# Second-layer row normalisation shared between the Vector and Scalar engines, TensorE warm-up matmuls at the layer boundary, and a reordered GpSimd unit

A Trainium2 kernel in raw Bass, reviewed for correctness before it was run.

## The reference

~~~python
import numpy as np
import jax
import jax.numpy as jnp
def _softmax(x, axis=-1):
    return jax.nn.softmax(x, axis=axis)
def _gelu(x):
    return jax.nn.gelu(x, approximate=True)
def _silu(x):
    return jax.nn.silu(x)
def _sigmoid(x):
    return jax.nn.sigmoid(x)
def _layernorm(x, axis=-1, eps=1e-5):
    m = jnp.mean(x, axis=axis, keepdims=True)
    v = jnp.var(x, axis=axis, keepdims=True)
    return (x - m) / jnp.sqrt(v + eps)
def _scatter_add(tgt, idx, src, axis=0):
    return tgt.at[idx].add(src)
def _segment_sum(src, seg, n):
    return jax.ops.segment_sum(src, seg, n)
kernel_name = 'mk_adj_resnorm_d2_adj_256_ec004c'
def setup_inputs(seed: int = 0):
    np.random.seed(seed)
    _w = jnp.asarray
    def _rec_inputs():
        import jax
        import jax.numpy as jnp
        _gk = jax.random.key(seed)
        x = -0.0002928 + 1 * jax.random.normal(jax.random.fold_in(_gk, 1), (8, 2048, 256), jnp.float32)
        _a = jax.random.bernoulli(jax.random.fold_in(_gk, 2), 0.00390625, (8, 2048, 2048))
        _a = jnp.logical_or(_a, jnp.eye(2048, dtype=bool))
        adj = _a.astype(jnp.int32)
        return x, adj
    x, adj = _rec_inputs()
    def _L0_gnn_setup():
        import jax, jax.numpy as jnp
        import numpy as np
        NEG_INF = -9000000000000000.0
        ALPHA = 0.2
        key = jax.random.key(seed)
        k1, k2, k3, k4 = jax.random.split(key, 4)
        B, N, C_IN, C_OUT, H = (8, 2048, 256, 256, 4)
        node_feats = jax.random.normal(k1, (B, N, C_IN), dtype=jnp.float32)
        adj_matrix = jax.random.randint(k2, (B, N, N), 0, 2, dtype=jnp.int32)
        eye = jnp.eye(N, dtype=jnp.int32)[None]
        adj_matrix = jnp.maximum(adj_matrix, eye)
        W = jax.random.normal(k3, (C_OUT, C_IN), dtype=jnp.float32) * (1.414 / np.sqrt(C_IN))
        b = jnp.zeros((C_OUT,), dtype=jnp.float32)
        a = jax.random.normal(k4, (H, 2 * (C_OUT // H)), dtype=jnp.float32) * 0.1
        return {'node_feats': node_feats, 'adj_matrix': adj_matrix, 'W': W, 'b': b, 'a': a}
    _L0_gnn_all = _L0_gnn_setup()
    _L0_gnn_in = {k: v for k, v in _L0_gnn_all.items() if k in ('W', 'b', 'a', )}
    del _L0_gnn_all
    def _L1_gnn_setup():
        import jax, jax.numpy as jnp
        import numpy as np
        NEG_INF = -1000000000.0
        LRELU_ALPHA = 0.2
        key = jax.random.key(seed)
        k1, k2, k3, k4, k5 = jax.random.split(key, 5)
        B, N, Din, H, F = (8, 1024, 256, 4, 64)
        X = jax.random.normal(k1, (B, N, Din), dtype=jnp.float32)
        A = jax.random.randint(k2, (B, N, N), 0, 2).astype(jnp.int32)
        W = jax.random.normal(k3, (Din, H * F), dtype=jnp.float32) * np.sqrt(2.0 / (Din + H * F))
        a_src = jax.random.normal(k4, (H, F), dtype=jnp.float32) * np.sqrt(2.0 / (1 + F))
        a_dst = jax.random.normal(k5, (H, F), dtype=jnp.float32) * np.sqrt(2.0 / (1 + F))
        return {'X': X, 'A': A, 'W': W, 'a_src': a_src, 'a_dst': a_dst}
    _L1_gnn_all = _L1_gnn_setup()
    _L1_gnn_in = {k: v for k, v in _L1_gnn_all.items() if k in ('W', 'a_src', 'a_dst', )}
    del _L1_gnn_all
    return {
        "x": x,
        "adj": adj,
        "L0_gnn_W": _L0_gnn_in["W"],
        "L0_gnn_b": _L0_gnn_in["b"],
        "L0_gnn_a": _L0_gnn_in["a"],
        "L1_gnn_W": _L1_gnn_in["W"],
        "L1_gnn_a_src": _L1_gnn_in["a_src"],
        "L1_gnn_a_dst": _L1_gnn_in["a_dst"],
    }
def reference(x, adj, L0_gnn_W, L0_gnn_b, L0_gnn_a, L1_gnn_W, L1_gnn_a_src, L1_gnn_a_dst):
    import jax
    import jax.numpy as jnp
    def _L0_gnn_ref(node_feats, adj_matrix, W, b, a):
        import jax, jax.numpy as jnp
        import numpy as np
        NEG_INF = -9000000000000000.0
        ALPHA = 0.2
        B, N, _ = node_feats.shape
        H, two_c = a.shape
        c = two_c // 2
        f = (jnp.einsum('bni,oi->bno', node_feats, W) + b).reshape(B, N, H, c)
        a_src, a_dst = (a[:, :c], a[:, c:])
        s_src = jnp.einsum('bnhc,hc->bnh', f, a_src)
        s_dst = jnp.einsum('bnhc,hc->bnh', f, a_dst)
        logits = jax.nn.leaky_relu(s_src[:, :, None, :] + s_dst[:, None, :, :], ALPHA)
        logits = jnp.where(adj_matrix[..., None] == 1, logits, NEG_INF)
        probs = jax.nn.softmax(logits, axis=2)
        out = jnp.einsum('bijh,bjhc->bihc', probs, f)
        return out.reshape(B, N, H * c)
    def _L1_gnn_ref(X, A, W, a_src, a_dst):
        import jax, jax.numpy as jnp
        import numpy as np
        NEG_INF = -1000000000.0
        LRELU_ALPHA = 0.2
        B, N, _ = X.shape
        H, F = a_src.shape
        Wh = (X @ W).reshape(B, N, H, F)
        e_src = jnp.einsum('bnhf,hf->bnh', Wh, a_src)
        e_dst = jnp.einsum('bjhf,hf->bjh', Wh, a_dst)
        e = jax.nn.leaky_relu(e_src[:, :, None, :] + e_dst[:, None, :, :], LRELU_ALPHA)
        mask = (A > 0)[..., None]
        e = jnp.where(mask, e, NEG_INF)
        alpha = jax.nn.softmax(e, axis=2)
        Hout = jnp.einsum('bijh,bjhf->bihf', alpha, Wh)
        Hout = jax.nn.elu(Hout)
        return Hout.reshape(B, N, H * F)
    x = _layernorm(x + _L0_gnn_ref(x, adj, L0_gnn_W, L0_gnn_b, L0_gnn_a), axis=-1)
    x = _layernorm(x + _L1_gnn_ref(x, adj, L1_gnn_W, L1_gnn_a_src, L1_gnn_a_dst), axis=-1)
    return x
_drawn_inputs = setup_inputs
def setup_inputs(seed=0):
    import zlib
    import numpy as np
    out = dict(_drawn_inputs(seed))
    spreads = {'L0_gnn_b': (0.0, 0.1)}
    factors = {}
    for name, (base, spread) in spreads.items():
        noise = np.random.default_rng([zlib.crc32(name.encode()), seed]).standard_normal(out[name].shape)
        drawn = base * np.exp(spread * noise) if base else spread * noise
        out[name] = jnp.asarray(drawn.astype(out[name].dtype))
    for name, factor in factors.items():
        out[name] = (out[name] * factor).astype(out[name].dtype)
    return out
~~~

## The kernel before

This version passed the check below.

Parts that the change does not touch are left out, as marked.

~~~python
from contextlib import ExitStack
import concourse.bass as bass
from concourse import mybir
F32 = mybir.dt.float32
F16 = mybir.dt.float16
I16 = mybir.dt.int16
I32 = mybir.dt.int32
ALU = mybir.AluOpType
ACT = mybir.ActivationFunctionType
AX = mybir.AxisListType
RMAX = bass.bass_isa.ReduceOp.max
P = 128
SLOPE = 0.2
SCALE = 2048.0
EPS = 1e-5
def gat_kernel(nc, x, adj, w0, b0, a0, w1, a1_src, a1_dst, out):
    B, N, D = x.shape
    H = a0.shape[0]
    C = D // H
    T = N // P
    K = D // P
    HALF = N // 2
    TI = HALF // P
    CE = C + 1
    R = 2 * CE
    LAYERS = 2
    UL = 2 * H
    UNITS = LAYERS * UL
    TP = T // 2
    PAIRS = UNITS * TP
    RING = 6
    LAG = 2
    RS = 2
    CH = 2 * TI
    CHB = 2 * CH
    GROUPS = T // 2
    PER_BANK = 512 // R
    EX = D + 2 * H
    EARLY = H
    ctx = ExitStack()
    with ctx:
        def sb(name, shape, dt=F32):
            return ctx.enter_context(nc.sbuf_tensor(name, shape, dt))
        def sem(name):
            return ctx.enter_context(nc.semaphore(name))
        stage = sb("stage", [P, RS, N // 2], I32)
        M = sb("M", [P, T, N], F16)
        X = sb("X", [P, T, D])
        xin = sb("xin", [P, 2, 2, D])
        XT = sb("XT", [P, 2, K, 2 * P])
        F = sb("F", [P, T, H, CE])
        V = sb("V", [P, H, T, 4, CE], F16)
        GL = sb("GL", [P, 2 * RING, HALF], F16)
# ... lines 54 to 59 left out
        E = sb("E", [P, LAYERS, 4, H, T])
# ... lines 61 to 70 left out
        sq = sb("sq", [P, TI])
        rs = sb("rs", [P, TI])
        nt = sb("nt", [P, TI])
        idh = sb("idh", [P, P], F16)
        idf = sb("idf", [P, P])
        Wx = sb("Wx", [P, LAYERS, K, EX])
# ... lines 77 to 82 left out
            .rearrange("p (t c) -> p t c", c=CE)
        bank = [ctx.enter_context(nc.psum_tensor(f"bank{i}", [P, 512], F32)) for i in range(8)]
        def acc(r):
            return bank[r // PER_BANK][:, (r % PER_BANK) * R:(r % PER_BANK + 1) * R]
        EVAC = [(0, 1), (1, 2), (2, 3), (3, 6)]
        PARTS = len(EVAC)
        s = {n: sem(n) for n in (
            "ident_ready w_dma wt_done wt_copied wa_done wa_copied const_ready "
            "xA_dma xB_dma out_dma stage0_dma stage1_dma xin0_dma xin1_dma mask_transposed mask_ready "
            "x_transposed xT_ready tiles_normed projected f_ready pmax_ready dmax_ready s_transposed sT_ready "
            "rows_dma sB0_dma sB1_dma expo_ready exp_ready factors_ready v_ready v0_ready "
            "z_ready g_ready g_used l_ready pair_done evacuated ev_read c2_ready recip_ready "
            "y_ready yneg_ready yexp_ready x_updated var_ready sqrt_ready norm_ready "
            "dve_step pool_step dve_waited pool_waited").split()}
        x_dma = [s["xA_dma"], s["xB_dma"]]
        stage_dma = [s["stage0_dma"], s["stage1_dma"]]
        sB_dma = [s["sB0_dma"], s["sB1_dma"]]
        xin_dma = [s["xin0_dma"], s["xin1_dma"]]
        s_rows = [nc.dram_tensor(f"s_rows{l}", [H, N], F32, kind="Internal").ap() for l in range(LAYERS)]
        assert 2 * H * T == P
        x_v = x.rearrange("b (t p) c -> b p t c", p=P)
        out_v = out.rearrange("b (t p) c -> b p t c", p=P)
        adj_v = adj.rearrange("b (t p) j -> b p t j", p=P)
        def unit(u):
            return u // UL, (u % UL) // H, u % H
        def first(v):
            return isinstance(v, int) and v <= 0
        short = next(n for n in range(RING) if (PAIRS - n * (RING - 1)) % RING == 0)
        full = (PAIRS - short * (RING - 1)) // RING
        before = full // 2
        SLOT = [i for n in range(full + short)
                for i in range(RING - 1 if before <= n < before + short else RING)]
        assert len(SLOT) == PAIRS
        def slot_before(pair):
            return next(q for q in range(pair - 1, pair - PAIRS, -1) if SLOT[q % PAIRS] == SLOT[pair])
        PAIR_STEPS = [[("G", p)] + ([("L", p - LAG)] if p >= LAG else []) for p in range(TP)]
        PAIR_STEPS[-1] += [("L", p) for p in range(TP - LAG, TP)]
        MASK_AT = {(c // H, 3 * (c % H) + 4): CH + c for c in range(CH)}
# ... lines 121 to 133 left out
        ROW_DMAS = 1 + 2 * H
        EARLY_G = 3
        ACT_LAG = 8
        EVAC_AT = 7
# ... lines 138 to 153 left out
        with nc.Block() as block:
            @block.sync
            def _(sp):
# ... lines 157 to 199 left out
                def loads(b, units, nxt, prev=None):
                    for k in range(units[0] * T, units[-1] * T + T):
                        u, j = k // T, k % T
                        c = MASK_AT.get((u, j))
                        if c is not None and c >= CH:
                            load_chunk(c, b, b * CHB + c)
                        elif c is not None and nxt is not None:
                            load_chunk(c, nxt, nxt * CHB + c)
                        if k in PREP0_AT and nxt is not None:
                            kind, g = PREP0_AT[k]
                            if kind == "T":
                                load_group(g, nxt)
                        if k == ROWS0_AT and nxt is not None:
                            rows0(nxt)
                        if k == (UNITS - 1) * T + 12:
                            sp.wait_ge(s["norm_ready"], b * 3 + 2)
                            sp.dma_start(out_v[b, :, 0:TI, :], X[:, 0:TI, :]).then_inc(s["out_dma"], 16)
                        if k == T // 2 and prev is not None:
                            sp.wait_ge(s["out_dma"], prev * 32 + 16)
                            sp.dma_start(X[:, 0:TI, :], x_v[b, :, 0:TI, :]).then_inc(x_dma[0], 16)
                        if k in (ROWS1_AT, UL * T):
                            rows1(b, int(k == UL * T))
                loads(0, range(0, EARLY), 1)
                if B > 1:
                    with sp.Fori(0, B - 1) as b:
                        loads(b, range(EARLY, UNITS), b + 1)
                        loads(b + 1, range(0, EARLY), None, b)
                        sp.wait_ge(s["norm_ready"], b * 3 + 3)
                        sp.dma_start(out_v[b, :, TI:T, :], X[:, TI:T, :]).then_inc(s["out_dma"], 16)
                        sp.wait_ge(s["out_dma"], b * 32 + 32)
# ... lines 230 to 232 left out
            def _(pe):
                pe.wait_ge(s["ident_ready"], 4)
                pe.wait_ge(s["w_dma"], 16 * (3 * K + 1 + LAYERS * 2 * H))
                for l in range(LAYERS):
                    src = Wo if l == 0 else Wx
                    for a in range(K):
                        for c in range(K):
                            last = pe.transpose(bank[l][:, (c * K + a) * P:(c * K + a + 1) * P],
                                                src[:, l, a, c * P:(c + 1) * P], idf[:, :])
                    last.then_inc(s["wt_done"], 1)
                pe.wait_ge(s["wt_copied"], 3)
                for l in range(LAYERS):
# ... lines 245 to 249 left out
                for o in range(K):
                    last = pe.matmul(bank[2][:, 64:64 + 2 * H], bwide[:, o, :], amat[:, 0, o, :],
                                     start=o == 0, stop=o == K - 1)
                last.then_inc(s["wa_done"], 1)
                def mask_chunk(c, c_all, bk, use):
                    pe.wait_ge(stage_dma[c % RS], 16 * use)
                    for q in range(TI):
                        last = pe.transpose(bank[bk][:, q * P // 2:(q + 1) * P // 2].bitcast(F16),
                                            stage[:, c % RS, q * P:(q + 1) * P].bitcast(F16)[:, ::2],
                                            idh[:, :])
                    last.then_inc(s["mask_transposed"], 1)
                def transpose_group(n, l, g, bk):
                    for c in range(K):
                        for t in range(2):
                            src = xin[:, g % 2, t, :] if l == 0 else X[:, 2 * g + t, :]
                            last = pe.transpose(bank[bk][:, (c * 2 + t) * P:(c * 2 + t + 1) * P],
                                                src[:, c * P:(c + 1) * P], idf[:, :])
                    last.then_inc(s["x_transposed"], 1)
                def project(n, l, t, bk):
                    pe.wait_ge(s["xT_ready"], n * GROUPS + t // 2 + 1)
                    for c in range(K):
                        last = pe.matmul(bank[bk][:, 0:EX], XT[:, t // 2 % 2, c, t % 2 * P:(t % 2 + 1) * P],
                                         Wx[:, l, c, :], start=c == 0, stop=c == K - 1)
                    last.then_inc(s["projected"], 1)
                def transpose_s(n, l, bk, tiles=T):
                    pe.wait_ge(s["f_ready"], n * T + tiles)
# ... lines 276 to 303 left out
                def bank_free(b, nxt, job):
                    kind, m, k = job
                    if kind == "M":
                        pe.wait_ge(s["mask_ready"], (b if m >= CH else nxt) * CHB + m + 1)
                        return
                    n = b * LAYERS + 1 if k in PREP1_AT else nxt * LAYERS
# ... lines 310 to 313 left out
                    else:
                        pe.wait_ge(s["sT_ready"], 3 * b + 2 if k in PREP1_AT else 3 * nxt + 1)
                def side_jobs(b, nxt, k):
                    u, j = k // T, k % T
                    c = MASK_AT.get((u, j))
                    if c is not None and (c >= CH or nxt is not None):
# ... lines 320 to 322 left out
                        c_all = (b if c >= CH else nxt) * CHB + c
                        mask_chunk(c, c_all, bk, (b if c >= CH else nxt) * (CHB // RS) + c // RS + 1)
                    prep = prep_plan(k)
                    if prep is None or (prep[0] == 0 and nxt is None):
                        return
                    l, (kind, m) = prep
                    n = b * LAYERS + 1 if l else nxt * LAYERS
                    bk, before = JOB_BANK[k, kind, m]
                    if before and (before[0] != "M" or before[1] >= CH or nxt is not None):
                        bank_free(b, nxt, before)
                    if kind == "T":
                        if l == 0:
                            pe.wait_ge(xin_dma[m % 2], 16 * (nxt * (GROUPS // 2) + m // 2 + 1))
                        elif m == 0:
                            pe.wait_ge(s["norm_ready"], b * 3 + 1)
                        transpose_group(n, l, m, bk)
                    elif kind == "P":
                        project(n, l, m, bk)
                    else:
                        transpose_s(n, l, bk, TI if l else T)
                def work(b, units, nxt):
                    for u in units:
                        l, half, h = unit(u)
                        n = b * LAYERS + l
                        if u == UL:
                            pe.wait_ge(s["evacuated"], PARTS * (b * UNITS + u))
                            prepare_at_once(b, 1, range(GROUPS // 2, GROUPS))
                            pe.wait_ge(s["sT_ready"], 3 * b + 3)
                            pe.wait_ge(s["v0_ready"], b + 1)
                        if half == 0 and u != UL:
                            pe.wait_ge(s["v_ready"], n * H + h + 1)
                        for jp in range(TP):
                            for kind, p in PAIR_STEPS[jp]:
                                q = "GL".index(kind)
                                pair = u * TP + p
                                if u == UL and (kind, p) == ("L", 0):
                                    pe.wait_ge(s["v_ready"], n * H + 1)
                                pe.wait_ge(s["l_ready" if q else "g_ready"], b * PAIRS + pair + 1)
                                for j in (2 * p, 2 * p + 1):
                                    for i in range(TI):
                                        r = q * TI + i
                                        for n_ev, (b0_, _) in enumerate(EVAC):
                                            if j == 0 and r == b0_ * PER_BANK and not first(b * UNITS + u):
                                                pe.wait_ge(s["evacuated"], PARTS * (b * UNITS + u - 1) + n_ev + 1)
                                        last = pe.matmul(
                                            acc(r), GL[:, SLOT[pair] * 2 + j % 2, i * P:(i + 1) * P],
                                            V[:, h, j, 2 * q:2 * q + 2, :].rearrange("p q c -> p (q c)"),
                                            start=(j == 0 and r % PER_BANK == 0), stop=j == T - 1,
                                            skip_group_check=True)
                                last.then_inc(s["pair_done" if q else "g_used"], 1)
                            for jj in range(2):
                                side_jobs(b, nxt, u * T + 2 * jp + jj)
# ... lines 375 to 382 left out
            def _(act):
# ... lines 384 to 395 left out
                def copy_sT(count, bk):
                    act.wait_ge(s["s_transposed"], count)
                    act.activation(sT[:, :], bank[bk][0:H * T, 0:P], ACT.Copy).then_inc(s["sT_ready"], 1)
                def factors(n, l):
                    act.wait_ge(s["expo_ready"], n + 1)
# ... lines 401 to 410 left out
                def evacuate(b, u):
                    act.wait_ge(s["pair_done"], (b * UNITS + u + 1) * TP)
                    if not first(b * UNITS + u):
                        act.wait_ge(s["ev_read"], b * UNITS + u)
                    if u == UL:
                        act.wait_ge(s["v0_ready"], b + 1)
                    for banks in EVAC:
                        for i in range(*banks):
                            m = min(PER_BANK, 2 * TI - PER_BANK * i)
                            last = act.activation(
                                ev[:, i * PER_BANK:i * PER_BANK + m, :, :].rearrange("p r q c -> p (r q c)"),
                                bank[i][:, 0:m * R], ACT.Copy)
                        last.then_inc(s["evacuated"], 1)
                def elu_exp(b, u):
                    count = b * UL + u % UL + 1
                    act.wait_ge(s["y_ready"], count)
                    act.activation(ye[:, :, :], y[:, :, :], ACT.Relu, scale=-1.0).then_inc(s["yneg_ready"], 1)
                    act.wait_ge(s["yneg_ready"], count)
                    act.activation(ye[:, :, :], ye[:, :, :], ACT.Exp, scale=-1.0).then_inc(s["yexp_ready"], 1)
                def norm_sqrt(b, l, half):
                    act.wait_ge(s["var_ready"], b * 4 + l * 2 + half + 1)
                    act.activation(sq[:, :], ve[:, :], ACT.Sqrt).then_inc(s["sqrt_ready"], 1)
                def store(b, half):
                    act.wait_ge(s["norm_ready"], b * 3 + half + 2)
                    act.dma_start(out_v[b, :, half * TI:(half + 1) * TI, :], X[:, half * TI:(half + 1) * TI, :])\
                        .then_inc(s["out_dma"], 16)
                for g in range(GROUPS):
                    copy_xT(0, g, g % 2)
                copy_sT(1, 4)
                factors(0, 0)
                spread_s(0, 0)
                def work(b, units, nxt, prev):
                    for u in units:
                        l, half, h = unit(u)
                        ul = u % UL
                        if u == UL:
                            copy_sT(3 * b + 2, JOB_BANK[S1_AT, "S", 0][0])
                            spread_s(b, u)
                            evacuate(b, u - 1)
                        act.wait_ge(sB_dma[u % 2], 16 * (b * (UNITS // 2) + u // 2 + 1))
                        for j in range(T):
                            if u == UL and j == 2 * EARLY_G:
                                norm_sqrt(b, 0, 1)
                                for g in range(GROUPS // 2, GROUPS):
# ... lines 455 to 463 left out
                            if j % 2:
                                ins.then_inc(s["z_ready"], 1)
                            if j == 1 and ul + 1 < UL and u != UL:
                                spread_s(b, u + 1)
                            if u == UNITS - 1 and j == 6 and nxt is not None:
                                factors(nxt * LAYERS, 0)
                            if j == EVAC_AT and ul > 0:
                                evacuate(b, u - 1)
                            if j == EVAC_AT and u == 0 and prev is not None:
                                evacuate(prev, UNITS - 1)
                            if j == 13 and l == 1 and ul >= 2:
                                elu_exp(b, u - 2)
                            if j == 13 and u in (0, 1) and prev is not None:
                                elu_exp(prev, UNITS - 2 + u)
                            if j == 1 and u == 6:
                                norm_sqrt(b, 0, 0)
                            if j == 5 and u == UNITS - 1:
                                norm_sqrt(b, 1, 0)
                            if j == 5 and u == 3 and prev is not None:
                                norm_sqrt(prev, 1, 1)
                            prep = prep_plan(u * T + j - ACT_LAG)
                            if prep is not None and (prep[0] == 1 or nxt is not None):
                                k = u * T + j - ACT_LAG
                                n = b * LAYERS + 1 if prep[0] else nxt * LAYERS
                                bk = JOB_BANK[k, *prep[1]][0]
                                if prep[1][0] == "T":
                                    copy_xT(n, prep[1][1], bk)
                                elif prep[1][0] == "S" and prep[0] == 0:
                                    copy_sT(3 * nxt + 1, bk)
                            if u == UNITS - 1 and j == 14 and nxt is not None:
                                spread_s(nxt, 0)
                work(0, range(0, EARLY), 1, None)
                if B > 1:
                    with act.Fori(0, B - 1) as b:
                        work(b, range(EARLY, UNITS), b + 1, None)
                        work(b + 1, range(0, EARLY), None, b)
                work(B - 1, range(EARLY, UNITS), None, None)
                evacuate(B - 1, UNITS - 1)
                elu_exp(B - 1, UNITS - 2)
                elu_exp(B - 1, UNITS - 1)
                norm_sqrt(B - 1, 1, 1)
                store(B - 1, 1)
                act.wait_ge(s["out_dma"], 32 * B)
            @block.gpsimd
            def _(pool):
                pool.memset(idh[:, :], 0.0).then_inc(s["ident_ready"], 1)
                pool.memset(idf[:, :], 0.0).then_inc(s["ident_ready"], 1)
                pool.wait_ge(s["ident_ready"], 2)
                for m in (idh, idf):
                    pool.affine_select(out=m[:, :], in_=m[:, :], compare_op=ALU.not_equal, fill=1.0, base=0,
                                       pattern=[[-1, P]], channel_multiplier=1).then_inc(s["ident_ready"], 1)
                pool.memset(amat[:, :, :, :], 0.0).then_inc(s["ident_ready"], 1)
                pool.memset(bx[:, 1, :], 0.0).then_inc(s["ident_ready"], 1)
                pool.memset(F[:, :, :, C:CE], 1.0).then_inc(s["ident_ready"], 1)
                pool.memset(sd[:, :, :, :, :], 0.0).then_inc(s["ident_ready"], 1)
                steps = [0, 0]
                def link(ins, wait=True):
                    steps[1] += 1
                    ins.then_inc(s["pool_step"], 1)
                    if wait:
                        pool.wait_ge(s["pool_step"], steps[0] + steps[1])
                def split_features(n, l, h, parts=(0, 1)):
                    for q in parts:
                        f = F[:, :, h, :]
                        e = E[:, l, q, h, :].unsqueeze(2).to_broadcast([P, T, CE])
                        link(pool.tensor_tensor(V[:, h, :, 2 * q, :], f, e, ALU.mult), False)
                        link(pool.tensor_tensor(vt[:, :, :], f, e, ALU.mult))
                        last = pool.tensor_tensor(V[:, h, :, 2 * q + 1, :], vt[:, :, :], V[:, h, :, 2 * q, :],
                                                  ALU.subtract)
                        if q != parts[-1]:
                            link(last)
                    last.then_inc(s["v_ready"], 1)
                def c2_read(b, u):
                    pool.wait_ge(s["c2_ready"], b * UNITS + u + 1)
                def combine(b, u):
# ... lines 539 to 549 left out
                def normalise(b, u):
                    l, half, h = unit(u)
                    pool.wait_ge(s["recip_ready"], b * UNITS + u + 1)
                    if (l == 1 and u % UL > 0 or u == 0) and not first(b * UNITS + u):
                        pool.wait_ge(s["x_updated"], b * UNITS + u)
                    ins = pool.tensor_tensor(y[:, :, :], c2[:, :, 0:C],
                                             rc[:, :].unsqueeze(2).to_broadcast([P, TI, C]), ALU.mult)
                    if l == 1:
                        ins.then_inc(s["y_ready"], 1)
                    else:
                        link(ins)
                        if h == 0:
                            pool.wait_ge(x_dma[half], 16 * (b + 1))
                        xs = X[:, half * TI:(half + 1) * TI, h * C:(h + 1) * C]
                        pool.tensor_tensor(xs, xs, y[:, :, :], ALU.add).then_inc(s["x_updated"], 1)
                def elu_add(b, u):
                    _, half, h = unit(u)
                    pool.wait_ge(s["yexp_ready"], b * UL + u % UL + 1)
                    pool.sem_inc(s["pool_waited"], 1)
                    link(pool.tensor_scalar(y[:, :, :], y[:, :, :], 0.0, -1.0, ALU.max, ALU.add))
                    link(pool.tensor_tensor(y[:, :, :], y[:, :, :], ye[:, :, :], ALU.add))
                    xs = X[:, half * TI:(half + 1) * TI, h * C:(h + 1) * C]
                    pool.tensor_tensor(xs, xs, y[:, :, :], ALU.add).then_inc(s["x_updated"], 1)
                def maximum(n):
                    pool.wait_ge(s["pmax_ready"], n + 1)
                    pool.sem_inc(s["pool_waited"], 1)
                    pool.partition_all_reduce(dmx[:, :], pm[:, :], P, RMAX).then_inc(s["dmax_ready"], 1)
                def work(b, units, nxt, prev):
                    for u in units:
                        l, half, h = unit(u)
                        n = b * LAYERS + l
                        if u == UL:
                            maximum(n)
                            c2_read(b, u - 2)
                            pool.wait_ge(s["factors_ready"], n + 1)
                            split_features(n, 1, 0, (1,))
                        elif u > 0 or prev is not None:
                            bb, w = (b, u - 1) if u > 0 else (prev, UNITS - 1)
                            if u == 0:
                                pool.wait_ge(s["v_ready"], n * H + 1)
                            elif w % UL < H - 1:
                                pool.wait_ge(s["v_ready"], n * H + h + 1)
                            else:
                                c2_read(bb, w - 1)
                            combine(bb, w)
                        if half == 0 and h + 1 < H:
                            if u == UL or u == 0 and prev is None:
                                pool.wait_ge(s["v_ready"], n * H + 1)
                            else:
                                c2_read(bb, w)
                            split_features(n, l, h + 1)
                        if l == 1 and u % UL >= 2:
                            elu_add(b, u - 2)
                        if u in (0, 1) and prev is not None:
                            elu_add(prev, UNITS - 2 + u)
                        if u != UL and (u > 0 or prev is not None):
                            normalise(bb, w)
                        if u == UNITS - 2 and nxt is not None:
                            maximum(nxt * LAYERS)
                        if u == UNITS - 1 and nxt is not None:
                            c2_read(bb, w)
                            pool.wait_ge(s["factors_ready"], nxt * LAYERS + 1)
                            split_features(nxt * LAYERS, 0, 0)
                maximum(0)
                pool.wait_ge(s["factors_ready"], 1)
                split_features(0, 0, 0)
                work(0, range(0, EARLY), 1, None)
                SPLIT, HALF_SPLIT = 5, 2
                BEFORE = H * SPLIT + 2 * (EARLY - 1)
                PER_BATCH = (2 * H - 1) * SPLIT + HALF_SPLIT + (UNITS - 1) + (UL - 1) + 2 * UL
                assert steps == [0, BEFORE], steps
                if B > 1:
                    with pool.Fori(0, B - 1) as b:
                        steps[0], steps[1] = b * PER_BATCH + BEFORE, 0
                        work(b, range(EARLY, UNITS), b + 1, None)
# ... lines 625 to 627 left out
                work(B - 1, range(EARLY, UNITS), None, None)
                c2_read(B - 1, UNITS - 2)
                combine(B - 1, UNITS - 1)
                elu_add(B - 1, UNITS - 2)
# ... lines 632 to 634 left out
            def _(dve):
# ... lines 636 to 640 left out
                dve.tensor_copy(Wx[:, :, :, D:EX].rearrange("p l k e -> p (l k) e"),
                                bank[2][:, 0:LAYERS * K * 8].rearrange("p (a e) -> p a e", e=8)[:, :, 0:2 * H])
                dve.tensor_copy(bx[:, 0, D:EX], bank[2][:, 64:64 + 2 * H]).then_inc(s["const_ready"], 1)
                steps = [0, 0]
                def link(ins, wait=True):
                    steps[1] += 1
                    ins.then_inc(s["dve_step"], 1)
# ... lines 648 to 679 left out
                def scale_factors(n, l):
                    dve.wait_ge(s["exp_ready"], n + 1)
                    dve.tensor_scalar(E[:, l, 0:2, :, :], E[:, l, 0:2, :, :], SCALE, None, ALU.mult)\
                        .then_inc(s["factors_ready"], 1)
                def reciprocal(b, u):
                    dve.wait_ge(s["c2_ready"], b * UNITS + u + 1)
                    dve.reciprocal(rc[:, :], c2[:, :, C]).then_inc(s["recip_ready"], 1)
                def stats(b, l, half, i):
                    if i == 0:
                        dve.wait_ge(s["x_updated"], b * UNITS + l * UL + half * H + H)
                    link(dve.bn_stats(st6[:, i, :], X[:, half * TI + i, :]), False)
                def variance(b):
# ... lines 692 to 695 left out
                    link(last)
                    dve.tensor_scalar(ve[:, :], mv[:, :, 1], EPS, None, ALU.add).then_inc(s["var_ready"], 1)
                def last_head(b, u):
                    l, half, h = unit(u)
# ... lines 700 to 705 left out
                    link(dve.tensor_tensor(
                        e4, e4,
                        E[:, l, 2:4, h, half * TI:(half + 1) * TI].unsqueeze(3).to_broadcast([P, 2, TI, CE]),
                        ALU.mult))
                    dve.wait_ge(s["x_updated"], b * UNITS + u)
                    dve.tensor_tensor(c2[:, :, :], ev[:, 0:TI, 0, :], ev[:, TI:2 * TI, 0, :], ALU.add)\
                        .then_inc(s["c2_ready"], 1)
                    reciprocal(b, u)
                    dve.sem_inc(s["ev_read"], 1)
                    dve.wait_ge(s["recip_ready"], b * UNITS + u + 1)
                    link(dve.tensor_tensor(y[:, :, :], c2[:, :, 0:C],
                                           rc[:, :].unsqueeze(2).to_broadcast([P, TI, C]), ALU.mult))
                    xs = X[:, half * TI:(half + 1) * TI, h * C:(h + 1) * C]
                    dve.tensor_tensor(xs, xs, y[:, :, :], ALU.add).then_inc(s["x_updated"], 1)
                def layer_norm(b, l, half):
                    dve.wait_ge(s["sqrt_ready"], b * 4 + l * 2 + half + 1)
                    link(dve.reciprocal(rs[:, :], sq[:, :]))
                    link(dve.tensor_tensor(nt[:, :], rs[:, :], rs[:, :], ALU.mult))
                    link(dve.tensor_tensor(nt[:, :], nt[:, :], ve[:, :], ALU.mult))
                    link(dve.tensor_scalar(nt[:, :], nt[:, :], -0.5, 1.5, ALU.mult, ALU.add))
                    link(dve.tensor_tensor(rs[:, :], rs[:, :], nt[:, :], ALU.mult))
                    for i in range(TI):
                        xi = X[:, half * TI + i, :]
                        last = dve.tensor_scalar(xi, xi, mv[:, i, 0:1], rs[:, i:i + 1], ALU.subtract, ALU.mult)
                        if (l, half) == (0, 1) and i % 2 == 1:
                            last.then_inc(s["tiles_normed"], 1)
                    if (l, half) != (0, 1):
                        last.then_inc(s["norm_ready"], 1)
                def first_head(n, b):
                    e = E[:, 1, 0, 0, :].unsqueeze(2).to_broadcast([P, T, CE])
                    dve.wait_ge(s["factors_ready"], n + 1)
                    dve.tensor_tensor(V[:, 0, :, 0, :], F[:, :, 0, :], e, ALU.mult)
                    dve.wait_ge(s["ev_read"], b * UNITS + UL)
                    link(dve.tensor_tensor(v0t, F[:, :, 0, :], e, ALU.mult))
                    dve.tensor_tensor(V[:, 0, :, 1, :], v0t, V[:, 0, :, 0, :], ALU.subtract).then_inc(s["v0_ready"], 1)
                for t in range(T):
# ... lines 742 to 744 left out
                scale_factors(0, 0)
                for c in range(CH):
                    mask_copy(c, c, 6 + c % 2)
                def side_jobs(b, nxt, prev, u, j):
                    l, half, h = unit(u)
                    ul = u % UL
                    if j == 12 and ul > 0:
                        reciprocal(b, u - 1)
                    if j == 12 and u == 0 and prev is not None:
                        reciprocal(prev, UNITS - 1)
                    for at, (bb, ll, hh) in ((5, (b, 0, 0)), (UNITS - 2, (b, 1, 0)), (2, (prev, 1, 1))):
                        if u == at and bb is not None:
                            j0 = 5 if ll else 1
                            if j0 <= j < j0 + TI:
                                stats(bb, ll, hh, j - j0)
                            if j == j0 + TI:
                                variance(bb)
                        if u == at + 1 and j == (7 if ll else 1) and bb is not None:
                            layer_norm(bb, ll, hh)
                    for k in range(u * T + {1: -2, 3: -2, 5: 0}.get(j, j - 3),
                                   u * T + {1: -2, 3: 0, 5: 4}.get(j, j - 1)) if j % 2 else ():
                        c = MASK_AT.get((k // T, k % T))
                        if c is not None and (c >= CH or nxt is not None):
                            mask_copy(c, (b if c >= CH else nxt) * CHB + c, JOB_BANK[k, "M", c][0])
                        prep = prep_plan(k)
                        if prep is not None and prep[1][0] == "P" and (prep[0] == 1 or nxt is not None):
                            n = b * LAYERS + 1 if prep[0] else nxt * LAYERS
                            t = prep[1][1]
                            features(n, prep[0], t, JOB_BANK[k, "P", t][0])
                            if prep[0] == 0 and t == T - 1:
                                partial_max(n, 0)
                    if u == UNITS - 2 and j == 15 and nxt is not None:
                        exponents(nxt * LAYERS, 0)
                    if u == UNITS - 1 and j == 6 and nxt is not None:
                        scale_factors(nxt * LAYERS, 0)
                def operands(u, p):
                    slot, half = SLOT[u * TP + p], unit(u)[1]
                    return (GL[:, slot * 2:slot * 2 + 2, :],
                            M[:, 2 * p:2 * p + 2, half * HALF:(half + 1) * HALF])
                def upper(b, u, p):
# ... lines 785 to 787 left out
                def lower(b, u, p):
                    g, m = operands(u, p)
                    dve.wait_ge(s["g_used"], b * PAIRS + u * TP + p + 1)
                    dve.tensor_tensor(g, m, g, ALU.subtract).then_inc(s["l_ready"], 1)
                def work(b, units, nxt, prev):
                    for u in units:
                        l, half, h = unit(u)
# ... lines 795 to 810 left out
                        if h == 0:
                            dve.wait_ge(s["mask_ready"], b * CHB + (CH if half == 0 else 2 * CH))
                        for jp in range(TP):
                            for step, (kind, p) in enumerate(PAIR_STEPS[jp]):
# ... lines 815 to 823 left out
                BEFORE = 1
                PER_BATCH = LAYERS + 2 * LAYERS * (TI + 6) + 1 + PARTS + 2
# ... lines 826 to 839 left out
_INS = ["x", "adj", "L0_gnn_W", "L0_gnn_b", "L0_gnn_a", "L1_gnn_W", "L1_gnn_a_src", "L1_gnn_a_dst"]
def kernel(**inputs):
# ... lines 842 to 847 left out
    for name in _INS:
        a = _np.ascontiguousarray(inputs[name])
        arrays[f"in_{name}_dram"] = a
        args.append(nc.dram_tensor(f"in_{name}_dram", a.shape, _mybir.dt.from_np(a.dtype), kind="ExternalInput").ap())
    out = nc.dram_tensor("out_0_dram", inputs["x"].shape, _mybir.dt.float32, kind="ExternalOutput").ap()
# ... lines 853 to 856 left out
~~~

## The change

The change takes work off the Vector engine and shortens stalls at the layer and batch boundaries. For layer 1, the Vector engine now computes only the per-row scale `rs` and the offset `nt = -mean * rs`. The Scalar engine applies them to X with one Identity activation per tile and signals `norm_ready`. TensorE runs 50 throwaway identity matmuls at the start of layer 1 to bring its clock up before the critical projection. GpSimd splits the next batch's first head before it finishes the ELU of the current one, and the statistics and output store move a few steps later to suit.

~~~diff
--- before.py
+++ after.py
@@ -23,8 +23,9 @@
     TI = HALF // P
     CE = C + 1
     R = 2 * CE
     LAYERS = 2
+    WARM_UP = 50
     UL = 2 * H
     UNITS = LAYERS * UL
     TP = T // 2
     PAIRS = UNITS * TP
@@ -91,9 +92,9 @@
             "xA_dma xB_dma out_dma stage0_dma stage1_dma xin0_dma xin1_dma mask_transposed mask_ready "
             "x_transposed xT_ready tiles_normed projected f_ready pmax_ready dmax_ready s_transposed sT_ready "
             "rows_dma sB0_dma sB1_dma expo_ready exp_ready factors_ready v_ready v0_ready "
             "z_ready g_ready g_used l_ready pair_done evacuated ev_read c2_ready recip_ready "
-            "y_ready yneg_ready yexp_ready x_updated var_ready sqrt_ready norm_ready "
+            "rs_ready y_ready yneg_ready yexp_ready x_updated var_ready sqrt_ready norm_ready "
             "dve_step pool_step dve_waited pool_waited").split()}
         x_dma = [s["xA_dma"], s["xB_dma"]]
         stage_dma = [s["stage0_dma"], s["stage1_dma"]]
         sB_dma = [s["sB0_dma"], s["sB1_dma"]]
@@ -210,9 +211,9 @@
                             if kind == "T":
                                 load_group(g, nxt)
                         if k == ROWS0_AT and nxt is not None:
                             rows0(nxt)
-                        if k == (UNITS - 1) * T + 12:
+                        if k == (UNITS - 1) * T + 15:
                             sp.wait_ge(s["norm_ready"], b * 3 + 2)
                             sp.dma_start(out_v[b, :, 0:TI, :], X[:, 0:TI, :]).then_inc(s["out_dma"], 16)
                         if k == T // 2 and prev is not None:
                             sp.wait_ge(s["out_dma"], prev * 32 + 16)
@@ -345,8 +346,11 @@
                         l, half, h = unit(u)
                         n = b * LAYERS + l
                         if u == UL:
                             pe.wait_ge(s["evacuated"], PARTS * (b * UNITS + u))
+                            pe.wait_ge(s["x_updated"], b * UNITS + UL)
+                            for _ in range(WARM_UP):
+                                pe.matmul(bank[5][:, 0:P], idh[:, :], idh[:, :], start=True, stop=True)
                             prepare_at_once(b, 1, range(GROUPS // 2, GROUPS))
                             pe.wait_ge(s["sT_ready"], 3 * b + 3)
                             pe.wait_ge(s["v0_ready"], b + 1)
                         if half == 0 and u != UL:
@@ -429,8 +433,14 @@
                     act.activation(ye[:, :, :], ye[:, :, :], ACT.Exp, scale=-1.0).then_inc(s["yexp_ready"], 1)
                 def norm_sqrt(b, l, half):
                     act.wait_ge(s["var_ready"], b * 4 + l * 2 + half + 1)
                     act.activation(sq[:, :], ve[:, :], ACT.Sqrt).then_inc(s["sqrt_ready"], 1)
+                def normalise_rows(b, half):
+                    act.wait_ge(s["rs_ready"], b * 2 + half + 1)
+                    for i in range(TI):
+                        xi = X[:, half * TI + i, :]
+                        last = act.activation(xi, xi, ACT.Identity, bias=nt[:, i:i + 1], scale=rs[:, i:i + 1])
+                    last.then_inc(s["norm_ready"], 1)
                 def store(b, half):
                     act.wait_ge(s["norm_ready"], b * 3 + half + 2)
                     act.dma_start(out_v[b, :, half * TI:(half + 1) * TI, :], X[:, half * TI:(half + 1) * TI, :])\
                         .then_inc(s["out_dma"], 16)
@@ -480,8 +490,12 @@
                             if j == 5 and u == UNITS - 1:
                                 norm_sqrt(b, 1, 0)
                             if j == 5 and u == 3 and prev is not None:
                                 norm_sqrt(prev, 1, 1)
+                            if j == 14 and u == UNITS - 1:
+                                normalise_rows(b, 0)
+                            if j == 14 and u == 3 and prev is not None:
+                                normalise_rows(prev, 1)
                             prep = prep_plan(u * T + j - ACT_LAG)
                             if prep is not None and (prep[0] == 1 or nxt is not None):
                                 k = u * T + j - ACT_LAG
                                 n = b * LAYERS + 1 if prep[0] else nxt * LAYERS
@@ -501,8 +515,9 @@
                 evacuate(B - 1, UNITS - 1)
                 elu_exp(B - 1, UNITS - 2)
                 elu_exp(B - 1, UNITS - 1)
                 norm_sqrt(B - 1, 1, 1)
+                normalise_rows(B - 1, 1)
                 store(B - 1, 1)
                 act.wait_ge(s["out_dma"], 32 * B)
             @block.gpsimd
             def _(pool):
@@ -597,20 +612,20 @@
                                 pool.wait_ge(s["v_ready"], n * H + 1)
                             else:
                                 c2_read(bb, w)
                             split_features(n, l, h + 1)
+                        if u == UNITS - 1 and nxt is not None:
+                            c2_read(bb, w)
+                            pool.wait_ge(s["factors_ready"], nxt * LAYERS + 1)
+                            split_features(nxt * LAYERS, 0, 0)
                         if l == 1 and u % UL >= 2:
                             elu_add(b, u - 2)
                         if u in (0, 1) and prev is not None:
                             elu_add(prev, UNITS - 2 + u)
                         if u != UL and (u > 0 or prev is not None):
                             normalise(bb, w)
                         if u == UNITS - 2 and nxt is not None:
                             maximum(nxt * LAYERS)
-                        if u == UNITS - 1 and nxt is not None:
-                            c2_read(bb, w)
-                            pool.wait_ge(s["factors_ready"], nxt * LAYERS + 1)
-                            split_features(nxt * LAYERS, 0, 0)
                 maximum(0)
                 pool.wait_ge(s["factors_ready"], 1)
                 split_features(0, 0, 0)
                 work(0, range(0, EARLY), 1, None)
@@ -723,8 +738,12 @@
                     link(dve.tensor_tensor(nt[:, :], rs[:, :], rs[:, :], ALU.mult))
                     link(dve.tensor_tensor(nt[:, :], nt[:, :], ve[:, :], ALU.mult))
                     link(dve.tensor_scalar(nt[:, :], nt[:, :], -0.5, 1.5, ALU.mult, ALU.add))
                     link(dve.tensor_tensor(rs[:, :], rs[:, :], nt[:, :], ALU.mult))
+                    if l == 1:
+                        dve.scalar_tensor_tensor(nt[:, :], mv[:, :, 0], -1.0, rs[:, :], ALU.mult, ALU.mult)\
+                            .then_inc(s["rs_ready"], 1)
+                        return
                     for i in range(TI):
                         xi = X[:, half * TI + i, :]
                         last = dve.tensor_scalar(xi, xi, mv[:, i, 0:1], rs[:, i:i + 1], ALU.subtract, ALU.mult)
                         if (l, half) == (0, 1) and i % 2 == 1:
@@ -753,9 +772,9 @@
                     if j == 12 and u == 0 and prev is not None:
                         reciprocal(prev, UNITS - 1)
                     for at, (bb, ll, hh) in ((5, (b, 0, 0)), (UNITS - 2, (b, 1, 0)), (2, (prev, 1, 1))):
                         if u == at and bb is not None:
-                            j0 = 5 if ll else 1
+                            j0 = 7 if ll else 1
                             if j0 <= j < j0 + TI:
                                 stats(bb, ll, hh, j - j0)
                             if j == j0 + TI:
                                 variance(bb)
~~~

## The check

The check is the build for the chip, then a run in the instruction-level simulator with its race detector on. The run must end, and the outputs must be finite and agree with the reference within bounds. The ways it can end:

A. it passes
B. a data race: two accesses to the same memory (SBUF, PSUM or DRAM) that nothing orders, a PSUM bank conflict among them
C. a semaphore race: a wait that different increments can meet, or an increment or clear that is not ordered with a wait and can change what the wait sees
D. deadlock or hang: instructions wait on each other for ever, whether the build finds the cycle, the simulator stops, or the run times out
E. NaN or inf turns up in an output or on the way
F. wrong values: finite, but they differ from the reference by more than the check allows
G. a read of memory that was never written or still holds another tile's data, or an access out of bounds
H. the build refuses the kernel: no space, an operand or instruction that the hardware rules do not allow, or a check of the builder such as low-precision accumulation
I. the chip stops the program with an error

## The review, before the run

Sizes used: T=16, TI=8, UL=8, UNITS=16, TP=8, PER_BANK=3, PARTS=4.

**`norm_ready`, now incremented by two engines.** This place deserves the least trust. Each batch still gives three increments: (0,0) from DVE, then (1,0) and (1,1) from ACT. A wait such as `b * 3 + 1` is sound only if they come in that order.
- DVE's (0,0) of batch b+1 waits for `sqrt_ready`. ACT raises that at u=6, after `normalise_rows(prev, 1)` at u=3 in its own stream.
- ACT's (1,0) waits for `rs_ready`. DVE raises that after its own (0,0) increment.

The chain is total, so the PE, SP and ACT waits keep their meaning. `rs_ready` rises twice a batch against `b * 2 + half + 1`.

**`rs`, `nt`, `mv`.**
- The `rs` product is linked before `scalar_tensor_tensor` reads it, and that instruction carries `rs_ready`.
- DVE next overwrites `rs` and `nt` in a later `layer_norm`. That first waits for a `sqrt_ready` which ACT raises after its `normalise_rows` reads, both at u=15→u=3 and at u=3→u=6.
- The early `return` skips only unlinked tile operations. Five links per call remain, so `TI + 6` in `PER_BATCH` holds.

**X.**
- ACT's in-place write follows DVE's `bn_stats` reads and the `x_updated` wait through `rs_ready`.
- The stores wait for `b * 3 + 2` and `b * 3 + 3`, and the reloads wait for `out_dma`.
- The tail calls `normalise_rows(B - 1, 1)` before `store`, whose wait is 3B.

**Bank 5 warm-up.**
- Accumulator r=15 lives in bank 5. `pe.wait_ge(s["evacuated"], PARTS * (b * UNITS + u))` covers the (3, 6) part of unit 7, so ACT has finished reading it.
- The writes are ordered by PE and nobody reads them. The first real r=15 matmul uses start=True, which clears the bank's `has_written` bits, so it overwrites the throwaway product.
- `idh` is constant after `ident_ready`. The output is [128,128] fp32, within one bank.
- The side-job bank table is not shown. A full-bank transpose could not share bank 5 with a live accumulator, so those jobs should sit in banks 6 and 7.

**New PE wait on `x_updated`, `b * 16 + 8`.**
- Units 0 to 6 come from GpSimd and unit 7 from `last_head`.
- `last_head` needs `evacuated` and b*16+7, neither of which needs PE past this point.
- PE would in any case wait next for `tiles_normed`, which follows that same X update. No cycle arises.

**Shifted steps.**
- With j0=7, stats run at j=7..14 and variance at j=15, inside the unit.
- ACT's `norm_sqrt` at j=5 of the next unit and DVE's `layer_norm` at j=7 come after it.
- ACT's wait at j=14 needs DVE only to j=7. By then ACT has released z pairs 0 to 6, so DVE is not starved.
- SP's store at k=255 is the last step of the batch, after any `rows0`, so `spread_s(nxt, 0)` cannot wait behind it.

**GpSimd reorder at u=15.**
- `bb, w` are set to (b, 14) before use. `c2_read(b, 14)` shows that PE is long past unit 12, the last reader of V head 0.
- `factors_ready` comes from DVE at u=15, j=6, which needs neither `elu_add(b, 13)` nor `normalise(b, 14)`.
- The order combine, split, elu, normalise already exists at u=1, so `vt`, `y`, `ye` and `c2` are not newly entangled.
- `normalise(b, 14)` still waits for x_updated b*16+14 before overwriting `y`.
- At the next u=0, combine's link should cover the c2 read-then-write. Combine's body is not shown, but unit 1, after a previous batch, already relies on this.
- The link total is unchanged.

**Numerics and operands.**
- x·rs − mean·rs in fp32 is equivalent to (x−mean)·rs at these magnitudes.
- The Trainium skill's ScalarE activation page allows `[128,1]` pointer scale and bias, applied as one fused multiply-add.
- Both tensor inputs of `scalar_tensor_tensor` start at partition 0.

**Unclosed by visible code.** DVE's call of `side_jobs` at j=14 is hidden. A skipped step would break the static link count, and j=15 was already in use.

Chances: A 0.88, B 0.04, C 0.02, D 0.02, E 0.005, F 0.015, G 0.005, H 0.01, I 0.005.

Forecast: A

## The result

The version passed the check.

## Which parts matter

Each of these was run through the same check:

- the change without its part at lines 601 to 612 (from `if l == 1 and u % UL >= 2:`) of the kernel before: passed the check
- the change without its part at lines 727 to 757 (from `for i in range(TI):`) of the kernel before: deadlocked ("DeadlockException: Deadlock detected! / simulate(): machine quiescent with 52 timeline(s) still parked — deadlock: /   core 0 I-12401: parked on SemWait { wait: SyncWait { sync_type: semaphore, id: 142, ant_name: Some("rs_ready"), wait_mode: sem_ge_reg, wait_value: None, wait_reg: Some("Activation_tmp_11694") }, receive_overhead_ns: 8 }")

## Why

**Two engines raise `norm_ready`, in a fixed order.** A wait such as `pe.wait_ge(s["norm_ready"], b * 3 + 1)` only counts. It therefore needs layer 0's increment from DVE before the two layer-1 increments from ACT.

- In batch b, `layer_norm(b, 0, 0)` runs at DVE's u=6. `rs_ready` for (1,0) follows at u=15 in the same stream, and ACT waits for it before its own increment.
- ACT's `normalise_rows(prev, 1)` sits at u=3, j=14. `norm_sqrt(b, 0, 0)` sits at u=6, j=1, later in the same stream. DVE's next (0,0) increment waits for that `sqrt_ready`.

So the order is DVE, ACT, ACT, three per batch. Dropping the `return` after `rs_ready` would have left DVE normalising X too and adding a second increment per layer-1 half (not run).

**The scale and offset.** `link(dve.tensor_tensor(rs[:, :], rs[:, :], nt[:, :], ALU.mult))` finishes before `scalar_tensor_tensor` reads `rs`. That instruction itself carries `rs_ready`, so ACT sees both tiles. DVE rewrites them only after a later `sqrt_ready`, which ACT raises after reading them. The early return skips no `link`, so the count behind `TI + 6` is unchanged.

**The run without the DVE part.**
- Waiter: ACT, in `act.wait_ge(s["rs_ready"], b * 2 + half + 1)`. Units 0 to 3 before the loop have `prev` None and do not reach it. The first arrival is the loop's first trip, u=15, j=14, with value 1.
- Expected producer: DVE's `layer_norm(b, 1, 0)` at u=15, j=7. ACT's `norm_sqrt(b, 1, 0)` at j=5 has already released it.

In that variant DVE goes on to the per-tile loop, and no instruction anywhere raises `rs_ready`. ACT waits for an increment that does not exist; there is no cycle. The tool's `rs_ready` and `sem_ge_reg` fit a wait inside the loop. With the part in place, `layer_norm` waits for the `sqrt_ready` of ACT's j=5, and the z pairs that DVE has reached by j=7 come from ACT steps before its wait at j=14, so the two meet.

**X.** The chain `x_updated` → `bn_stats` → variance → `rs_ready` puts every add into the half before ACT's in-place write. The stores wait for `norm_ready`, and the reload waits for `out_dma`. At the tail `normalise_rows(B - 1, 1)` precedes `store(B - 1, 1)`, whose wait is 3B. Swapped, ACT would wait for its own later increment (not run).

**Bank 5.** Accumulator r=15 is in bank 15 // 3 = 5, evacuated by the part `(3, 6)`. `pe.wait_ge(s["evacuated"], PARTS * (b * UNITS + u))` stands before the warm-up, so ACT's read is over. With the warm-up ahead of that wait, ACT and PE could meet in the bank (not run). Afterwards r=15 begins with `start` true, since 15 % 3 is 0, so the throwaway product does not remain.

**The wait on `x_updated`.** The value 16b+8 is completed by `last_head` for unit 7. It needs unit 7's evacuation and 16b+7 updates, both from work that precedes PE's wait.

**GpSimd order.** The run with the old order passed, so the move is not needed for correctness, and the full version passed the check with it.

**Not settled.** The `j0` shift was removed only together with the new DVE code. Neither it, the moved store nor the warm-up was tested alone. `JOB_BANK` and `prepare_at_once` are not printed, so sharing of bank 5 with other jobs is closed by the pass rather than by reading.

## On a chip

The pass does not show that the warm-up pays. By the Trainium skill's TensorE page, 50 cold matmuls of 128 columns take about 50 × 107 ns ≈ 5.3 µs, more than the roughly 3.4 µs busy window, but that window is free-running and no chip timing is shown. No chip run is shown for the ordering or the values either; those rest on the code and the simulator.

## The review in hindsight

The forecast was right. The deciding step was the treatment of `norm_ready`: with the increments now split over two engines, the review asked whether their order is forced. It found the link from ACT's u=3 work through `sqrt_ready` at u=6 to DVE's next increment. It also compared the j=14 wait with the j=7 producer, the very pair that the run without the DVE part breaks. Its view that the GpSimd move entangles nothing new agrees with both the full version and the run with the old order passing.

One small flaw: "PE would in any case wait next for `tiles_normed`" is stated as fact, but only the increments of `tiles_normed` are printed, and no wait on it. The conclusion does not need it, because `last_head` depends on nothing PE does after the new wait. Placing the side jobs in banks 6 and 7 was likewise an inference, and it was marked as one.

## What to carry to other kernels

When work moves from one engine to another, follow the completion semaphore: list every increment in order, and check that a chain of waits forces that order wherever two engines now raise it and a wait counts only part of their increments. Check that each new wait has a producer in the changed kernel, whether new or already there; here, removing the DVE part left ACT waiting for ever on `rs_ready`. For throwaway matmuls, check that the bank's last reader is waited for first and that the next real group in the bank starts fresh.
